# A change to a kernel

A Trainium2 kernel in raw Bass for eight cores. Each change is traced through the code before it is run; then its result is given, and at the end why.

## The inputs

From the reference program:

~~~python
kernel_name = 'mk_recurrent_d1_jaxref_1024_d7847b'
def setup_inputs(seed: int = 0):
    np.random.seed(seed)
    _w = jnp.asarray
    def _L0_attn_setup():
        import jax, jax.numpy as jnp
        import numpy as np
        D_MODEL, D_STATE, EXPAND = (1024, 64, 2)
        D_INNER = EXPAND * D_MODEL
        BATCH, SEQ = (4, 2048)
        def _scan_recurrence(a, b):
            def combine(e1, e2):
                a1, b1 = e1
                a2, b2 = e2
                return (a1 * a2, a2 * b1 + b2)
            _, h = jax.lax.associative_scan(combine, (a, b), axis=1)
            return h
        key = jax.random.key(seed)
        ks = jax.random.split(key, 7)
        s = lambda *d: 1.0 / np.sqrt(d[0])
        x = jax.random.normal(ks[0], (BATCH, SEQ, D_MODEL), dtype=jnp.float32)
        W_in = jax.random.normal(ks[1], (D_MODEL, 2 * D_INNER), dtype=jnp.float32) * s(D_MODEL)
        W_xp = jax.random.normal(ks[2], (D_INNER, 2 * D_STATE + 1), dtype=jnp.float32) * s(D_INNER)
        W_B = jax.random.normal(ks[3], (D_STATE, D_INNER), dtype=jnp.float32) * s(D_STATE)
        W_C = jax.random.normal(ks[4], (D_STATE, D_INNER), dtype=jnp.float32) * s(D_STATE)
        W_out = jax.random.normal(ks[5], (D_INNER, D_MODEL), dtype=jnp.float32) * s(D_INNER)
        D = jnp.ones((D_INNER,), dtype=jnp.float32)
        A_log = jnp.asarray(np.log(0.01), dtype=jnp.float32)
        return {'x': x, 'W_in': W_in, 'W_xp': W_xp, 'W_B': W_B, 'W_C': W_C, 'W_out': W_out, 'D': D, 'A_log': A_log}
    _L0_attn_in = _L0_attn_setup()
    def _L0_ffn_setup():
        import jax, jax.numpy as jnp
        import numpy as np
        TOP_K = 2
        key = jax.random.key(seed)
        ks = jax.random.split(key, 7)
        B_, S, D, F, E, R = (2, 2048, 1024, 4096, 4, 4)
        x = jax.random.normal(ks[0], (B_, S, D), dtype=jnp.float32)
        Wg = jax.random.normal(ks[1], (E, D), dtype=jnp.float32) * (1.0 / np.sqrt(D))
        bg = jnp.zeros((E,), dtype=jnp.float32)
        Wi = jax.random.normal(ks[2], (F, D), dtype=jnp.float32) * (1.0 / np.sqrt(D))
        Wo = jax.random.normal(ks[3], (D, F), dtype=jnp.float32) * (1.0 / np.sqrt(F))
        A = jax.random.normal(ks[4], (E, R, D), dtype=jnp.float32) * (1.0 / np.sqrt(D))
        Bm = jax.random.normal(ks[5], (E, F, R), dtype=jnp.float32) * 0.01
        return {'x': x, 'Wg': Wg, 'bg': bg, 'Wi': Wi, 'Wo': Wo, 'A': A, 'B': Bm}
    _L0_ffn_in = _L0_ffn_setup()
    _d = {
        "L0_attn_x": _L0_attn_in["x"],
        "L0_attn_W_in": _L0_attn_in["W_in"],
        "L0_attn_W_xp": _L0_attn_in["W_xp"],
        "L0_attn_W_B": _L0_attn_in["W_B"],
        "L0_attn_W_C": _L0_attn_in["W_C"],
        "L0_attn_W_out": _L0_attn_in["W_out"],
        "L0_attn_D": _L0_attn_in["D"],
        "L0_attn_A_log": _L0_attn_in["A_log"],
        "L0_ffn_Wg": _L0_ffn_in["Wg"],
        "L0_ffn_bg": _L0_ffn_in["bg"],
        "L0_ffn_Wi": _L0_ffn_in["Wi"],
        "L0_ffn_Wo": _L0_ffn_in["Wo"],
        "L0_ffn_A": _L0_ffn_in["A"],
        "L0_ffn_B": _L0_ffn_in["B"],
    }
    _x0 = _d["L0_attn_x"]
    _d["L0_attn_x"] = jax.random.normal(jax.random.fold_in(jax.random.key(seed), 1), (8, 4096, 1024), dtype=_x0.dtype)
    del _x0
    return _d
~~~

## The kernel

This version passes the check below. Parts that the changes do not touch are left out, as marked.

~~~python
import contextlib
import numpy as np
import ml_dtypes
import concourse.bass as bass
import concourse.mybir as mybir
from concourse.bass_utils import run_bass_kernel_spmd
F32 = mybir.dt.float32
BF16 = mybir.dt.bfloat16
AF = mybir.ActivationFunctionType
ALU = mybir.AluOpType
AX = mybir.AxisListType
S = 4096
DM = 1024
DI = 2048
DS = 64
FF = 4096
NE = 4
KC = DM // 128
MC = DI // 128
T = 512
NT = S // T
NB = T // 128
NG = 8
SET_EXP_LN = 6
SET_SILU = 18
AT_L2 = 4
AT_TR = (12, 20)
AT_LOW = 25
AT_GATE = 29
AT_SPREAD = 10
AT_FOLD = 12
AT_BC0 = 12
def build_program():
    nc = bass.Bass("TRN2", target_bir_lowering=False, dynamic_dma_scratch_size=8192)
    bfnp = ml_dtypes.bfloat16
    def din(name, shape):
        return nc.dram_tensor(name, shape, F32, kind="ExternalInput").ap()
    x_d = din("x", [S, DM])
    wi_d = din("wi", [NG * 2, 128, KC * 256])
    wo_d = din("wo", [16, 128, 4 * 512])
    win_d = din("w_in", [MC, 128, 2 * KC * 128])
    wout_d = din("w_out", [4, 128, 4 * DM])
    wbc_d = din("w_bc", [128, DI])
    wint_d = din("w_int", [KC, 128, MC * 128])
    wxp_d = din("w_xp", [128, MC * 129])
    apad_d = din("a_pad", [128, KC * 128])
    bstk_d = din("b_stk", [128, NG * 128])
    bg_d = din("bg", [128, NE])
    dcol_d = din("dcol", [128, MC])
    alog_d = din("a_log", [128, 1])
    out_d = nc.dram_tensor("out", [S, DM], F32, kind="ExternalOutput").ap()
    xnT_d = nc.dram_tensor("xnT", [NT, 128, KC * T], BF16, kind="Internal").ap()
    g_d = nc.dram_tensor("g", [S, DM], BF16, kind="Internal").ap()
    idb_d = nc.inline_tensor(np.eye(128, dtype=bfnp), name="c_idb").ap()
    sel = np.zeros((128, NE), np.float32)
    sel[16:16 + NE] = np.eye(NE)
    sel_d = nc.inline_tensor(sel, name="c_sel").ap()
    rank_d = nc.inline_tensor(np.tile(np.arange(NE, 0, -1, dtype=np.float32), (128, NB)), name="c_rank").ap()
    def load_act_set(e, setid):
        e.add_instruction(mybir.InstLoadActFuncSet(
            name=nc.get_next_instruction_name(), act_func_set_id=setid, ins=[], outs=[]))
    es = contextlib.ExitStack()
    with es:
        def sem(name):
            return es.enter_context(nc.semaphore(name))
        idb = es.enter_context(nc.sbuf_tensor("idb", [128, 128], BF16))
        selt = es.enter_context(nc.sbuf_tensor("selt", [128, NE], F32))
        rank = es.enter_context(nc.sbuf_tensor("rank", [128, NB * NE], F32))
        bgr = es.enter_context(nc.sbuf_tensor("bgr", [128, NE], F32))
        dcol = es.enter_context(nc.sbuf_tensor("dcol_s", [128, MC], F32))
        alog = es.enter_context(nc.sbuf_tensor("alog", [128, 1], F32))
        nacol = es.enter_context(nc.sbuf_tensor("nacol", [128, 1], F32))
        epsc = es.enter_context(nc.sbuf_tensor("epsc", [128, 1], F32))
        hcar = es.enter_context(nc.sbuf_tensor("hcar", [128, MC], F32))
        stat = [es.enter_context(nc.sbuf_tensor(f"stat{i}", [128, 12], F32)) for i in range(2)]
        mv = es.enter_context(nc.sbuf_tensor("mv", [128, 2 * NB], F32))
        lnv = es.enter_context(nc.sbuf_tensor("lnv", [128, NB], F32))
        rstd = es.enter_context(nc.sbuf_tensor("rstd", [128, NB], F32))
        def small(name, n):
            return es.enter_context(nc.sbuf_tensor(name, [128, n], F32))
# ... lines 81 to 84 left out
        arena = es.enter_context(nc.sbuf_tensor("arena", [128, 219168], mybir.dt.uint8))
        base = nc.sbuf_base - 219168
        top = [base]
        def region(n):
            at = top[0]
            top[0] += n
            return at
        def at(name, n, dt, addr):
            return nc.alloc_sbuf_tensor_at(name, [128, n], dt, offset=addr)
        r_wi, r_wo0, r_wo1, r_h = region(65536), region(32768), region(32768), region(32768)
        r_xnt, r_x, r_xn, r_mx = region(8192), region(8192), region(4128), region(4096)
        r_r1, r_v2, r_g = region(4096), region(4096), region(4096)
        r_ba, r_low, r_l, r_w, r_ex = region(4096), region(2048), region(2048), region(2048), region(8192)
        assert top[0] - base <= 219168, top[0] - base
        Wi = at("Wi", 32768, BF16, r_wi)
        Wo = at("Wo", 32768, BF16, r_wo0)
        h = at("h", FF // 128 * T, BF16, r_h)
        xnT = at("xnT_s", KC * T, BF16, r_xnt)
        xb = [at(f"xb{i}", DM, F32, r_x + 4096 * i) for i in range(2)]
        xh = [at(f"xh{i}", DM, F32, r_h + 4096 * i) for i in range(NB)]
        xnb = [at(f"xnb{i}", DM, BF16, r_xn + 2048 * i) for i in range(2)]
        m1x, mdx, w1x, w2x = (at(n, NB * 128, BF16, r_mx + 1024 * i)
                              for i, n in enumerate(("m1x", "mdx", "w1x", "w2x")))
        r1 = [at(f"r1_{i}", 1024, BF16, r_r1 + 2048 * i) for i in range(2)]
        v2 = [at(f"v2_{i}", 1024, BF16, r_v2 + 2048 * i) for i in range(2)]
        gout = at("gout", NB * 512, BF16, r_g)
        Bstk = at("Bstk", NG * 128, BF16, r_ba)
        Apad = at("Apad", KC * 128, BF16, r_ba + 2048)
        lowsb = at("lowsb", T, F32, r_low)
        L1 = at("L1", T, BF16, r_l)
        LD = at("LD", T, BF16, r_l + 1024)
# ... lines 116 to 120 left out
        WproD = at("WproD", KC * 128, BF16, r_mx + 2048)
        W_in = at("W_in", 32768, BF16, r_wi)
        W_out = at("W_out", 16384, BF16, r_wo0)
        ybf = [at(f"ybf{i}", MC * T, BF16, r_wo1 + 16384 * i) for i in range(2)]
# ... lines 125 to 128 left out
        szs = [at(f"szs{i}", T, BF16, r_h + 28672 + 1024 * i) for i in range(4)]
        xo = [at(f"xo{i}", DM, F32, a) for i, a in enumerate((r_x, r_x + 4096, r_mx, r_xnt))]
        bx = [at(f"bx{i}", T, F32, r_r1 + 2048 * i) for i in range(2)]
        hb = [at(f"hb{i}", T, F32, r_v2 + 2048 * i) for i in range(2)]
        t1 = [at(f"t1_{i}", T, F32, r_g + 2048 * i) for i in range(2)]
        WBC = at("WBC", DI, BF16, r_ba)
        arep = [at("arep0", T, F32, r_low), at("arep1", T, F32, r_l)]
        bcr = [at(f"bcr{i}", T, BF16, r_w + 1024 * i) for i in range(2)]
        rl = at("rl", T, F32, r_ex)
        la = at("la", T, F32, r_ex + 2048)
        gi = [at(f"gi{i}", DM, BF16, a) for i, a in enumerate((r_ex + 4096, r_ex + 6144, r_xnt + 4096, r_xnt + 6144))]
        tmp = [at("tmp0", T, F32, r_xn), at("tmp1", T, F32, r_xn + 2048)]
        PS = es.enter_context(nc.psum_tensor("ps", [128, 4096], F32))
        def bank(i):
            return PS[:, 512 * i:512 * (i + 1)]
# ... lines 144 to 150 left out
        s_x = [sem("s_x0"), sem("s_x1")]
        s_eps = sem("s_eps")
        s_zero = sem("s_zero")
        s_st = sem("s_st")
        s_mv = sem("s_mv")
        s_ln = sem("s_ln")
        s_rs = sem("s_rs")
        s_xn = sem("s_xn")
        s_tr = sem("s_tr")
        s_xt = sem("s_xt")
        s_xst = sem("s_xst")
        s_low = sem("s_low")
        s_lsb = sem("s_lsb")
        s_gt = sem("s_gt")
        s_gc = sem("s_gc")
        s_dif = sem("s_dif")
        s_m2 = sem("s_m2")
        s_ex = sem("s_ex")
        s_mx = sem("s_mx")
# ... lines 170 to 172 left out
        s_tile = sem("s_tile")
        s_upq = sem("s_upq")
        s_r1 = sem("s_r1")
        s_v1 = sem("s_v1")
# ... lines 177 to 208 left out
        s_gi = [sem(f"s_gi{i}") for i in range(4)]
        s_os = [sem(f"s_os{i}") for i in range(4)]
        def place(m):
            return m % 2 if m < NB * NT - 2 else m - (NB * NT - 2) + 2
        with nc.Block() as blk:
            @blk.sync
            def _(sp):
                def load_x(n):
                    sp.dma_start(out=xb[n % 2][:], in_=x_d[n * 128:(n + 1) * 128, :]).then_inc(s_x[n % 2], 16)
                for n in range(NB):
                    sp.dma_start(out=xh[n][:], in_=x_d[n * 128:(n + 1) * 128, :]).then_inc(s_xh[n], 16)
                sp.dma_start(out=idb[:], in_=idb_d).then_inc(s_id, 16)
                for dst, src in ((selt, sel_d), (rank, rank_d), (bgr, bg_d), (dcol, dcol_d), (alog, alog_d)):
                    sp.dma_start(out=dst[:], in_=src).then_inc(s_cst, 16)
                for t in range(NT):
                    sp.wait_ge(s_xt, NB * (t + 1))
                    sp.dma_start(out=xnT_d[t], in_=xnT[:]).then_inc(s_xst, 16)
                    if t + 1 < NT:
                        for b in range(NB):
                            n = NB * (t + 1) + b
                            if n - 2 >= NB:
                                sp.wait_ge(s_xn, n - 1)
                            load_x(n)
                    if t == NT - 1:
                        sp.wait_ge(s_xst, 16 * NT)
                        sp.wait_ge(s_upq, NG * NT)
                        sp.dma_start(out=xnTB[0][:], in_=xnT_d[0]).then_inc(s_xl[0], 16)
                    for half in range(2):
                        sp.wait_ge(s_g, 8 * t + 4 * half + 4)
                        sp.dma_start(out=g_d[t * T:(t + 1) * T, half * 512:(half + 1) * 512]
                                     .rearrange("(b p) d -> p b d", p=128),
                                     in_=gout.rearrange("p (b d) -> p b d", d=512)).then_inc(s_gst, 16)
                def load_xg(m):
                    i = place(m)
                    sp.dma_start(out=xo[i][:], in_=x_d[m * 128:(m + 1) * 128, :]).then_inc(s_xo[i], 16)
                    sp.dma_start(out=gi[i][:], in_=g_d[m * 128:(m + 1) * 128, :]).then_inc(s_gi[i], 16)
                def store(m):
                    i = place(m)
                    sp.wait_ge(s_ox, 2 * m + 2)
                    sp.dma_start(out=out_d[m * 128:(m + 1) * 128, :], in_=xo[i][:]).then_inc(s_os[i], 16)
                sp.wait_ge(s_gst, 16 * 2 * NT)
                sp.wait_ge(s_dn, 8 * NT)
                sp.dma_start(out=xnTB[1][:], in_=xnT_d[1]).then_inc(s_xl[1], 16)
                sp.wait_ge(s_fold, KC)
                load_xg(0)
                load_xg(1)
                for t in range(1, NT):
                    if t + 1 < NT:
                        sp.wait_ge(s_xz, 2 * MC * t)
                        sp.dma_start(out=xnTB[(t + 1) % 2][:], in_=xnT_d[t + 1]).then_inc(s_xl[(t + 1) % 2], 16)
                    for b in range(NB):
                        m = NB * (t - 1) + b
                        store(m)
                        sp.wait_ge(s_os[m % 2], 16 * (m // 2 + 1))
                        load_xg(m + 2)
                    if t == NT - 1:
                        sp.wait_ge(s_xz, 2 * MC * t)
                        sp.wait_ge(s_dlm, NT)
                        load_xg(NB * NT - 2)
                        load_xg(NB * NT - 1)
                for m in range(NB * (NT - 1), NB * NT):
                    store(m)
                sp.wait_ge(s_os[0], 16 * (NB * NT // 2 - 1))
                sp.wait_ge(s_os[1], 16 * (NB * NT // 2 - 1))
                sp.wait_ge(s_os[2], 16)
                sp.wait_ge(s_os[3], 16)
            @blk.gpsimd
            def _(pool):
                def load_wi(i):
                    pool.dma_start(out=Wi[:, i * 2048:(i + 1) * 2048], in_=wi_d[i]).then_inc(s_wi[i], 16)
                for n in range(NB - 1):
                    pool.wait_ge(s_xh[n], 16)
                pool.dma_start(out=Apad[:], in_=apad_d).then_inc(s_ap, 16)
                load_wi(0)
                load_wi(1)
                pool.dma_start(out=Bstk[:], in_=bstk_d).then_inc(s_bst, 16)
                for i in range(2, 16):
                    load_wi(i)
                for i in range(16):
                    pool.dma_start(out=Wo[:, i * 2048:(i + 1) * 2048], in_=wo_d[i]).then_inc(s_wo[i], 16)
                def load_wint(kc):
                    pool.dma_start(out=winT[kc % 2][:], in_=wint_d[kc]).then_inc(s_wit[kc % 2], 16)
                pool.wait_ge(s_tr, NB * NT)
                pool.dma_start(out=Wxp[:], in_=wxp_d).then_inc(s_wxp, 16)
                pool.wait_ge(s_xn, NB * NT)
                load_wint(0)
                load_wint(1)
                for mc in range(MC):
                    if mc % 2 == 0:
                        pool.wait_ge(s_upq, NG * (NT - 1) + mc // 2 + 1)
                    if mc == MC - 2:
                        pool.wait_ge(s_xl[0], 16)
                    pool.dma_start(out=W_in[:, mc * 2048:(mc + 1) * 2048], in_=win_d[mc]).then_inc(s_wi[mc], 16)
                pool.wait_ge(s_tile, 9 * NT)
                pool.dma_start(out=WBC[:], in_=wbc_d).then_inc(s_wbc, 16)
                for kc in range(2, KC):
                    pool.wait_ge(s_fold, kc - 1)
                    load_wint(kc)
                pool.wait_ge(s_dn, 8 * (NT - 1) + 4)
                for i in range(4):
                    pool.dma_start(out=W_out[:, i * 4096:(i + 1) * 4096], in_=wout_d[i]).then_inc(s_wo[i], 16)
                def softplus(t):
                    pool.wait_ge(s_dl, 4 * t + 4)
                    pool.tensor_tensor(rl[:], rl[:], la[:], op=ALU.add).then_inc(s_spl, 1)
                softplus(0)
                for t in range(NT):
                    for mc in range(MC):
                        n = MC * t + mc
                        if t + 1 < NT:
                            pool.wait_ge(s_hs, n + 1)
                            pool.tensor_copy(hcar[:, mc:mc + 1], hb[n % 2][:, T - 1:T]).then_inc(s_hc, 1)
                        if mc == 9 and t + 1 < NT:
                            softplus(t + 1)
            @blk.tensor
            def _(pe):
                def transposes(n, bk):
                    pe.wait_ge(s_xn, n + 1)
                    pb = bank(bk).bitcast(BF16)
                    for kc in range(KC):
                        mm = pe.transpose(pb[:, kc * 128:(kc + 1) * 128], xnb[n % 2][:, kc * 128:(kc + 1) * 128],
                                          idb[:])
                    mm.then_inc(s_tr, 1)
                def low(t, bk):
                    pe.wait_ge(s_xt, NB * (t + 1))
                    for kc in range(KC):
                        mm = pe.matmul(bank(bk), Apad[:, kc * 128:(kc + 1) * 128], xnT[:, kc * T:(kc + 1) * T],
                                       start=(kc == 0), stop=(kc == KC - 1))
                    mm.then_inc(s_low, 1)
                def gates(t, bk):
                    pe.wait_ge(s_lsb, t + 1)
                    for b in range(NB):
                        mm = pe.matmul(bank(bk)[:, b * NE:(b + 1) * NE], lowsb[:, b * 128:(b + 1) * 128], selt[:],
                                       start=True, stop=True)
                    mm.then_inc(s_gt, 1)
                def spread(t, bks):
                    pe.wait_ge(s_mx, 10 * (t + 1))
                    for src, bk in zip((m1x, mdx, w1x, w2x), bks):
                        for b in range(NB):
                            mm = pe.matmul(bank(bk)[:, b * 128:(b + 1) * 128], src[:, b * 128:(b + 1) * 128], idb[:],
                                           start=True, stop=True)
                        mm.then_inc(s_sp, 1)
                def rank_pass(g, src, opens):
                    for q in range(4):
                        mm = pe.matmul(bank(4 * (g % 2) + q), Bstk[32 * q:32 * q + 32, g * 128:(g + 1) * 128],
                                       src[32 * q:32 * q + 32, :], start=(q in opens), stop=(q not in opens),
                                       tile_position=(32 * q, 0), skip_group_check=True)
                    return mm
                def base(t, g, q, opens):
                    if t == 0 and q % 2 == 0:
                        pe.wait_ge(s_wi[2 * g + q // 2], 16)
                    for kc in range(KC):
                        c = (2 * g + q // 2) * 2048 + kc * 256 + (q % 2) * 128
                        mm = pe.matmul(bank(4 * (g % 2) + q), Wi[:, c:c + 128], xnT[:, kc * T:(kc + 1) * T],
                                       start=(opens and kc == 0), stop=(kc == KC - 1), skip_group_check=True)
                    return mm
                def section(t, g):
                    if g > 0:
                        pe.wait_ge(s_r1, 16 * t + 2 * g)
                        mm = rank_pass(g - 1, LD, ())
                    if g < NG:
                        mm = rank_pass(g, L1, () if t == 0 and g == 0 else (2, 3))
                    mm.then_inc(s_tile, 1)
                def up(t):
                    for g in range(NG):
# ... lines 373 to 386 left out
                        if t == 0 and g == 0:
                            base(t, g, 2, True)
                            base(t, g, 3, True).then_inc(s_upq, 1)
                            spread(0, (4, 5, 6, 7))
                            pe.wait_ge(s_l, 2)
                            pe.wait_ge(s_bst, 16)
                            section(t, g)
                        else:
                            section(t, g)
                            base(t, g, 2, False)
                            base(t, g, 3, False).then_inc(s_upq, 1)
                def fold(kc):
                    if kc == 0:
                        pe.wait_ge(s_wxp, 16)
                    pe.wait_ge(s_wit[kc % 2], 16 * (kc // 2 + 1))
                    if kc >= 4:
                        pe.wait_ge(s_fcp, 2 * (kc - 3))
                    for i in range(MC):
                        mm = pe.matmul(bank(4 + kc % 4)[:, 0:129], winT[kc % 2][:, i * 128:(i + 1) * 128],
                                       Wxp[:, i * 129:(i + 1) * 129], start=(i == 0), stop=(i == MC - 1))
                    mm.then_inc(s_fold, 1)
                def raw_bc(t):
                    pe.wait_ge(s_xl[t % 2], 16 * (t // 2 + 1))
                    for kc in range(KC):
                        mm = pe.matmul(bank(0), WproBC[:, kc * 128:(kc + 1) * 128], xnTB[t % 2][:, kc * T:(kc + 1) * T],
                                       start=(kc == 0), stop=(kc == KC - 1))
                    mm.then_inc(s_bcm, 1)
                    for kc in range(KC):
                        mm = pe.matmul(bank(1), WproD[:, kc * 128:(kc + 1) * 128], xnTB[t % 2][:, kc * T:(kc + 1) * T],
                                       start=(kc == 0), stop=(kc == KC - 1))
                    mm.then_inc(s_dlm, 1)
                def down(t):
                    last = t == NT - 1
                    for half in range(2):
                        if half == 0:
                            pe.wait_ge(s_v2, 16 * t + 14)
                        else:
                            if last:
                                pe.wait_ge(s_fcp, 2 * KC)
                            else:
                                pe.wait_ge(s_lsb, t + 2)
                                pe.wait_ge(s_gc, 15 * (t + 1) + 1)
                        for fc in range(32):
                            if half == 0:
                                if fc == AT_L2:
                                    section(t, NG)
                                if not last:
                                    if fc == AT_TR[0]:
                                        pe.wait_ge(s_v2, 16 * t + 16)
                                        transposes(NB * (t + 1), 4)
                                        transposes(NB * (t + 1) + 1, 5)
                                    if fc == AT_TR[1]:
                                        transposes(NB * (t + 1) + 2, 6)
                                        transposes(NB * (t + 1) + 3, 7)
                                    if fc == AT_LOW:
                                        low(t + 1, 4)
                                    if fc == AT_GATE:
                                        gates(t + 1, 5)
                                elif fc >= AT_FOLD and fc % 2 == 0 and (fc - AT_FOLD) // 2 < KC:
                                    if fc == AT_FOLD:
                                        pe.wait_ge(s_v2, 16 * t + 16)
                                    fold((fc - AT_FOLD) // 2)
                                if fc % 2 == 0:
                                    pe.wait_ge(s_h, 16 * t + fc // 2 + 1)
                            else:
                                if fc == AT_SPREAD and not last:
                                    pe.wait_ge(s_g, 8 * t + 4)
                                    spread(t + 1, (0, 1, 2, 3))
                                if fc == AT_BC0 and last:
                                    pe.wait_ge(s_g, 8 * t + 4)
                                    raw_bc(0)
                            if t == 0 and fc % 4 == 0:
                                pe.wait_ge(s_wo[8 * half + fc // 4], 16)
                            for b in range(NB):
                                mm = pe.matmul(bank(4 * half + b), h[:, fc * T + b * 128:fc * T + (b + 1) * 128],
                                               Wo[:, (32 * half + fc) * 512:(32 * half + fc + 1) * 512],
                                               start=(fc == 0), stop=(fc == 31), skip_group_check=True)
                                if fc == 31:
                                    mm.then_inc(s_dn, 1)
                pe.wait_ge(s_id, 16)
# ... lines 467 to 506 left out
                def out_pass(t, u, mc, bk):
                    b, half = u // 2, u % 2
                    return pe.matmul(bank(bk), ybf[t % 2][:, mc * T + b * 128:mc * T + (b + 1) * 128],
                                     W_out[:, mc * DM + half * 512:mc * DM + (half + 1) * 512],
                                     start=(mc == 0), stop=(mc == MC - 1))
                def out_unit(t, u, bk):
                    for mc in range(MC):
                        if u == 0:
                            pe.wait_ge(s_y, MC * t + mc + 1)
                        if t == 0 and u == 0 and mc % 4 == 0:
                            pe.wait_ge(s_wo[mc // 4], 32)
                        mm = out_pass(t, u, mc, bk)
                    mm.then_inc(s_ou, 1)
# ... lines 520 to 547 left out
            def _(dve):
                def stats(n):
                    if n < NB:
                        dve.wait_ge(s_xh[n], 16)
                    else:
                        dve.wait_ge(s_x[n % 2], 16 * ((n - NB) // 2 + 1))
                    src = xh[n] if n < NB else xb[n % 2]
                    for i in range(2):
                        dve.bn_stats(stat[n % 2][:, 6 * i:6 * i + 6], src[:, 512 * i:512 * i + 512]
                                     ).then_inc(s_st, 1)
                    dve.wait_ge(s_st, 2 * n + 2)
                    b = n % NB
                    dve.bn_aggr(mv[:, 2 * b:2 * b + 2], stat[n % 2][:]).then_inc(s_mv, 1)
                def norm(n):
                    dve.wait_ge(s_rs, n + 1)
                    if n >= 2:
                        dve.wait_ge(s_tr, n - 1)
                    src = xh[n] if n < NB else xb[n % 2]
                    dve.tensor_scalar(xnb[n % 2][:], src[:], mv[:, 2 * (n % NB):2 * (n % NB) + 1],
                                      rstd[:, n % NB:n % NB + 1],
                                      op0=ALU.subtract, op1=ALU.mult).then_inc(s_xn, 1)
                gc = [0]
                def chain(inst):
                    gc[0] += 1
                    inst.then_inc(s_gc, 1)
                    dve.wait_ge(s_gc, gc[0])
                def v(t):
                    return t.rearrange("p (b e) -> p b e", e=NE)
                def wide(t):
                    return t[:].unsqueeze(2).broadcast_to([128, NB, NE])
                def gate(t, bk):
                    dve.wait_ge(s_gt, t + 1)
                    if t == 0:
                        dve.wait_ge(s_cst, 16 * 5)
                    chain(dve.tensor_tensor(v(lg), v(bank(bk)[:, 0:NB * NE]),
                                            bgr[:].unsqueeze(1).broadcast_to([128, NB, NE]), op=ALU.add))
                    chain(dve.reduce_max(m1[:].unsqueeze(2), v(lg), axis=AX.X))
                    dve.tensor_tensor(v(dif), v(lg), wide(m1), op=ALU.subtract).then_inc(s_dif, 1)
                    dve.wait_ge(s_dif, t + 1)
                    chain(dve.tensor_scalar(raw[:], dif[:], 0.0, None, op0=ALU.is_ge))
                    chain(dve.tensor_tensor(key[:], raw[:], rank[:], op=ALU.mult))
                    chain(dve.reduce_max(k1[:].unsqueeze(2), v(key), axis=AX.X))
                    chain(dve.tensor_tensor(v(msk1), v(key), wide(k1), op=ALU.is_ge))
                    chain(dve.scalar_tensor_tensor(dif2[:], msk1[:], -1e30, dif[:], op0=ALU.mult, op1=ALU.add))
                    dve.reduce_max(m2[:].unsqueeze(2), v(dif2), axis=AX.X).then_inc(s_m2, 1)
                    dve.wait_ge(s_m2, t + 1)
                    chain(dve.tensor_tensor(v(raw), v(dif2), wide(m2), op=ALU.is_ge))
                    chain(dve.tensor_tensor(key[:], raw[:], rank[:], op=ALU.mult))
                    chain(dve.reduce_max(k2[:].unsqueeze(2), v(key), axis=AX.X))
                    chain(dve.tensor_tensor(v(msk2), v(key), wide(k2), op=ALU.is_ge))
                    chain(dve.tensor_tensor(msk2[:], msk2[:], msk1[:], op=ALU.subtract))
                    dve.wait_ge(s_ex, 2 * t + 2)
                    chain(dve.reduce_sum(ssum[:].unsqueeze(2), v(exv), axis=AX.X))
                    chain(dve.reciprocal(w1c[:], ssum[:]))
                    chain(dve.tensor_tensor(w2c[:], e2[:], w1c[:], op=ALU.mult))
                    for src, dst in ((msk1, m1x), (msk2, mdx)):
                        for q in range(4):
                            dve.tensor_copy(
                                dst.rearrange("p (b c) -> p b c", c=128)[:, :, 32 * q:32 * q + 16]
                                .rearrange("p b (e r) -> p b e r", r=4),
                                v(src).unsqueeze(3).broadcast_to([128, NB, NE, 4])).then_inc(s_mx, 1)
                    for src, dst in ((w1c, w1x), (w2c, w2x)):
                        dve.tensor_copy(dst.rearrange("p (b c) -> p b c", c=128),
                                        src[:].unsqueeze(2).broadcast_to([128, NB, 128])).then_inc(s_mx, 1)
                def masked(t, bks):
                    if t > 0:
                        dve.wait_ge(s_tile, 9 * t)
                    dve.wait_ge(s_lsb, t + 1)
                    for i, dst in enumerate((L1, LD)):
                        dve.wait_ge(s_sp, 4 * t + i + 1)
                        dve.tensor_tensor(dst[:], bank(bks[i]), lowsb[:], op=ALU.mult).then_inc(s_l, 1)
                def first(t, g, pr):
                    n = 16 * t + 2 * g + pr
                    dve.wait_ge(s_r1, n + 1)
                    if g == 0 and pr == 0:
                        dve.wait_ge(s_wr, 2 * (t + 1))
                        if t > 0:
                            dve.wait_ge(s_dn, 8 * t)
                    dve.tensor_tensor(h[:, (4 * g + 2 * pr) * T:(4 * g + 2 * pr + 2) * T].rearrange("p (c t) -> p c t", t=T),
                                      r1[pr].rearrange("p (c t) -> p c t", t=T),
                                      w1r[:].unsqueeze(1).broadcast_to([128, 2, T]), op=ALU.mult).then_inc(s_v1, 1)
                def second(t, g):
                    for pr in range(2):
                        n = 16 * t + 2 * g + pr
                        dve.wait_ge(s_tile, 9 * t + g + 2)
                        if n >= 2:
                            dve.wait_ge(s_h, n - 1)
                        b0 = 4 * (g % 2) + 2 * pr
                        dve.scalar_tensor_tensor(v2[pr].rearrange("p (c t) -> p c t", t=T),
                                                 PS[:, 512 * b0:512 * b0 + 1024].rearrange("p (c t) -> p c t", t=T), 0.0,
                                                 w2r[:].unsqueeze(1).broadcast_to([128, 2, T]),
                                                 op0=ALU.max, op1=ALU.mult).then_inc(s_v2, 1)
                    for pr in range(2):
                        n = 16 * t + 2 * g + pr
                        hp = h[:, (4 * g + 2 * pr) * T:(4 * g + 2 * pr + 2) * T]
                        dve.wait_ge(s_v2, n + 1)
                        dve.wait_ge(s_v1, n + 1)
                        dve.tensor_tensor(hp, hp, v2[pr][:], op=ALU.add).then_inc(s_h, 1)
# ... lines 646 to 659 left out
                for t in range(NT):
                    nxt = NB * (t + 1)
                    more = t + 1 < NT
                    for g in range(NG):
                        if g > 0:
                            second(t, g - 1)
                        first(t, g, 0)
                        if more and g in (1, 2, 5, 6):
                            stats(nxt + (1, 2, 5, 6).index(g))
                        if more and g in (3, 4):
                            norm(nxt + g - 3)
                        first(t, g, 1)
                    second(t, NG - 1)
                    if more:
                        norm(nxt + 2)
                        norm(nxt + 3)
                        gate(t + 1, 5)
                        masked(t + 1, (0, 1))
                for kc in range(KC):
                    dve.wait_ge(s_fold, kc + 1)
                    pf = bank(4 + kc % 4)
                    dve.tensor_copy(WproBC[:, kc * 128:(kc + 1) * 128], pf[:, 1:129]).then_inc(s_fcp, 1)
                    dve.tensor_copy(WproD[:, kc * 128:(kc + 1) * 128], pf[:, 0:1].broadcast_to([128, 128])
                                    ).then_inc(s_fcp, 1)
                N = MC * NT
                def unit(t, u, bk):
# ... lines 686 to 690 left out
                    if u % 2 == 0:
                        dve.wait_ge(s_gi[i], 16 * (m // 2 + 1 if i < 2 else 1))
                        dve.wait_ge(s_xo[i], 16 * (m // 2 + 1 if i < 2 else 1))
                    if k >= 2:
                        dve.wait_ge(s_ox, k - 1)
# ... lines 696 to 699 left out
                for n in range(N + 2):
                    t, mc = divmod(n, MC)
                    if n <= N and n % 2 == 0 and n // 2 >= 9:
                        k = n // 2 - 9
                        unit(k // 8, k % 8, 7)
                    if n < N:
                        dve.wait_ge(s_bce, 4 * (n // 2) + (1 if n % 2 == 0 else 3))
                        dve.wait_ge(s_xze, 2 * n + 1)
                        dve.tensor_tensor(bx[n % 2][:], Bsb[n % 4][:], xis[n % 4][:], op=ALU.mult).then_inc(s_bx, 1)
# ... lines 709 to 717 left out
                    if 1 <= n <= N:
                        k = n - 1
                        dve.wait_ge(s_hs, k + 1)
                        dve.wait_ge(s_bce, 4 * (k // 2) + (2 if k % 2 == 0 else 4))
                        if k >= 2:
                            dve.wait_ge(s_y, k - 1)
                        elif k == 0:
                            dve.wait_ge(s_gst, 16 * 2 * NT)
                        dve.tensor_tensor(t1[k % 2][:], Csb[k % 4][:], hb[k % 2][:], op=ALU.mult).then_inc(s_ch, 1)
                    if n < N:
# ... lines 728 to 734 left out
                        dve.tensor_tensor_scan(hb[n % 2][:], arep[t % 2][:], bx[n % 2][:],
                                               0.0 if t == 0 else hcar[:, mc:mc + 1], op0=ALU.mult, op1=ALU.add
                                               ).then_inc(s_hs, 1)
                    if 1 <= n <= N:
# ... lines 739 to 744 left out
            @blk.scalar
            def _(act):
                def inv_std(n):
                    act.wait_ge(s_mv, n + 1)
                    b = n % NB
                    act.activation(lnv[:, b:b + 1], mv[:, 2 * b + 1:2 * b + 2], AF.Ln, bias=epsc[:]).then_inc(s_ln, 1)
                    act.wait_ge(s_ln, n + 1)
                    act.activation(rstd[:, b:b + 1], lnv[:, b:b + 1], AF.Exp, scale=-0.5).then_inc(s_rs, 1)
                def evict_xnT(n, bk):
                    t, b = divmod(n, NB)
                    act.wait_ge(s_tr, n + 1)
                    if t > 0:
                        act.wait_ge(s_xst, 16 * t)
                    act.activation(xnT.rearrange("p (k t) -> p k t", t=T)[:, :, b * 128:(b + 1) * 128],
                                   bank(bk).bitcast(BF16).rearrange("p (k t) -> p k t", t=128), AF.Identity
                                   ).then_inc(s_xt, 1)
                def evict_low(t, bk):
                    act.wait_ge(s_low, t + 1)
                    if t > 0:
                        act.wait_ge(s_l, 2 * t)
                    act.activation(lowsb[:], bank(bk), AF.Identity).then_inc(s_lsb, 1)
                def exps(t):
                    act.wait_ge(s_dif, t + 1)
                    act.activation(exv[:], dif[:], AF.Exp).then_inc(s_ex, 1)
                    act.wait_ge(s_m2, t + 1)
                    act.activation(e2[:], m2[:], AF.Exp).then_inc(s_ex, 1)
                def weights(t, bks):
                    if t > 0:
                        act.wait_ge(s_v2, 16 * t)
                    for i, dst in enumerate((w1r, w2r)):
                        act.wait_ge(s_sp, 4 * t + 3 + i)
                        act.activation(dst[:], bank(bks[i]), AF.Identity).then_inc(s_wr, 1)
                def first(t, g, pr):
                    n = 16 * t + 2 * g + pr
                    act.wait_ge(s_tile, 9 * t + g + 1)
                    if pr == 1:
                        act.wait_ge(s_upq, NG * t + g + 1)
                    if n >= 2:
                        act.wait_ge(s_v1, n - 1)
                    b0 = 4 * (g % 2) + 2 * pr
                    act.activation(r1[pr][:], PS[:, 512 * b0:512 * b0 + 1024], AF.Relu).then_inc(s_r1, 1)
                def gunits(t, half):
                    k = 2 * t + half
                    if k > 0:
                        act.wait_ge(s_gst, 16 * k)
                    for b in range(NB):
                        act.wait_ge(s_dn, 8 * t + 4 * half + b + 1)
                        act.activation(gout[:, b * 512:(b + 1) * 512], bank(4 * half + b), AF.Silu).then_inc(s_g, 1)
# ... lines 793 to 812 left out
                for b in range(NB - 1):
                    inv_std(b)
                evict_xnT(0, 4)
                inv_std(NB - 1)
                for b in range(1, NB):
                    evict_xnT(b, 4 + b)
                evict_low(0, 4)
                exps(0)
# ... lines 821 to 825 left out
                for t in range(NT):
                    nxt = NB * (t + 1)
                    more = t + 1 < NT
                    for g in range(NG):
                        first(t, g, 0)
                        if more and g in (2, 3, 6, 7):
                            inv_std(nxt + (2, 3, 6, 7).index(g))
                        first(t, g, 1)
                    if more:
                        for b in range(NB):
                            evict_xnT(nxt + b, 4 + b)
                        evict_low(t + 1, 4)
                        exps(t + 1)
                    load_act_set(act, SET_SILU)
                    gunits(t, 0)
                    if more:
                        weights(t + 1, (2, 3))
                    else:
                        act.wait_ge(s_nac, 2)
                        delta(0)
# ... lines 846 to 868 left out
_NC_CACHE = {}
def kernel(L0_attn_x, L0_attn_W_in, L0_attn_W_xp, L0_attn_W_B, L0_attn_W_C,
           L0_attn_W_out, L0_attn_D, L0_attn_A_log, L0_ffn_Wg, L0_ffn_bg,
           L0_ffn_Wi, L0_ffn_Wo, L0_ffn_A, L0_ffn_B):
    f32 = np.float32
    def c(a):
        return np.ascontiguousarray(a, f32)
    x = c(np.asarray(L0_attn_x, f32))
    W_in = np.asarray(L0_attn_W_in, f32)
    W_xp = np.asarray(L0_attn_W_xp, f32)
    W_out = np.asarray(L0_attn_W_out, f32)
    Wg = np.asarray(L0_ffn_Wg, f32)
    Am = np.asarray(L0_ffn_A, f32)
    Bm = np.asarray(L0_ffn_B, f32)
    wi = c(np.asarray(L0_ffn_Wi, f32).T.reshape(KC, 128, 16, 256).transpose(2, 1, 0, 3)).reshape(16, 128, -1)
    wo = c(np.asarray(L0_ffn_Wo, f32).T.reshape(8, 4, 128, 2, 512).transpose(3, 0, 2, 1, 4)).reshape(16, 128, -1)
    win = c(W_in.reshape(KC, 128, 2, MC, 128).transpose(3, 1, 2, 0, 4)).reshape(MC, 128, -1)
    wout = c(W_out.reshape(4, 4, 128, DM).transpose(0, 2, 1, 3)).reshape(4, 128, -1)
    wbc = c(np.concatenate([np.asarray(L0_attn_W_B, f32), np.asarray(L0_attn_W_C, f32)], 0))
    wint = c(W_in[:, :DI].reshape(KC, 128, MC, 128).transpose(0, 3, 2, 1)).reshape(KC, 128, -1)
    wxp = c(W_xp.reshape(MC, 128, 129).transpose(1, 0, 2)).reshape(128, -1)
    a_cols = np.zeros((DM, 128), f32)
    b_rows = np.zeros((128, NG, 128), f32)
    for q in range(4):
        for e in range(NE):
            for r in range(4):
                a_cols[:, 32 * q + 4 * e + r] = Am[e, r]
                b_rows[32 * q + 4 * e + r] = Bm[e, :, r].reshape(NG, 4, 128)[:, q]
    a_cols[:, 16:16 + NE] = Wg.T
    a_pad = c(a_cols.reshape(KC, 128, 128).transpose(1, 0, 2)).reshape(128, -1)
    bg = c(np.tile(np.asarray(L0_ffn_bg, f32).reshape(1, NE), (128, 1)))
    dcol = c(np.asarray(L0_attn_D, f32).reshape(MC, 128).T)
    a_log = c(np.tile(np.asarray(L0_attn_A_log, f32).reshape(1, 1), (128, 1)))
    key = "v2"
    if key not in _NC_CACHE:
        _NC_CACHE[key] = build_program()
    nc = _NC_CACHE[key]
    shared = dict(wi=wi, wo=wo, w_in=win, w_out=wout, w_bc=wbc, w_int=wint, w_xp=wxp, a_pad=a_pad,
                  b_stk=c(b_rows.reshape(128, -1)), bg=bg, dcol=dcol, a_log=a_log)
    in_maps = [dict(x=c(x[i]), **shared) for i in range(8)]
    res = run_bass_kernel_spmd(nc, in_maps, core_ids=list(range(8)))
    return np.stack([res.results[i]["out"] for i in range(8)], axis=0)
~~~

## The check

Each version is built for the chip and then run in the instruction-level simulator with its race detector on. The run must end, and the outputs must be finite and agree with the reference within bounds. A version can fail by a data race, a semaphore race, a deadlock, NaN or inf, wrong values, a read of memory that it has not written, or a refusal by the build. The simulator fills memory that was never written with NaN and refuses most reads of bytes that still belong to an earlier tile. The race detector takes semaphore waits and drains, with what follows from them, as order. Queue order serves between TensorE's matmuls and transposes, except in the row-tile case below; on another engine it does not order a compute instruction's write after an earlier compute instruction's read, whatever the distance. It also counts as data races, when nothing orders them, two engines on one PSUM bank and 32-partition quadrant, reads included; two matmuls from different row tiles of one tiling mode into one bank and quadrant; and two Pool instructions in which different Q7 cores both read or both write the same 16 partitions, the cores being counted from each operand's start partition. A wait on an engine's compute instruction covers its earlier compute instructions. Most reads of SBUF or PSUM bytes last written under another tensor's name are refused, padding included.

## Change 1, to the kernel above

~~~diff
--- before.py
+++ after.py
@@ -24,7 +24,6 @@
 SET_EXP_LN = 6
 SET_SILU = 18
 AT_L2 = 4
-AT_TR = (12, 20)
 AT_LOW = 25
 AT_GATE = 29
 AT_SPREAD = 10
@@ -50,6 +49,7 @@
     alog_d = din("a_log", [128, 1])
     out_d = nc.dram_tensor("out", [S, DM], F32, kind="ExternalOutput").ap()
     xnT_d = nc.dram_tensor("xnT", [NT, 128, KC * T], BF16, kind="Internal").ap()
+    xq_d = nc.dram_tensor("xq_d", [2, 128, DM], BF16, kind="Internal").ap()
     g_d = nc.dram_tensor("g", [S, DM], BF16, kind="Internal").ap()
     idb_d = nc.inline_tensor(np.eye(128, dtype=bfnp), name="c_idb").ap()
     sel = np.zeros((128, NE), np.float32)
@@ -102,6 +102,7 @@
         xnT = at("xnT_s", KC * T, BF16, r_xnt)
         xb = [at(f"xb{i}", DM, F32, r_x + 4096 * i) for i in range(2)]
         xh = [at(f"xh{i}", DM, F32, r_h + 4096 * i) for i in range(NB)]
+        xq = [at(f"xq{i}", DM, BF16, r_ex + 4096 + 2048 * i) for i in range(2)]
         xnb = [at(f"xnb{i}", DM, BF16, r_xn + 2048 * i) for i in range(2)]
         m1x, mdx, w1x, w2x = (at(n, NB * 128, BF16, r_mx + 1024 * i)
                               for i, n in enumerate(("m1x", "mdx", "w1x", "w2x")))
@@ -157,6 +158,8 @@
         s_rs = sem("s_rs")
         s_xn = sem("s_xn")
         s_tr = sem("s_tr")
+        s_xs = [sem("s_xs0"), sem("s_xs1")]
+        s_xq = [sem("s_xq0"), sem("s_xq1")]
         s_xt = sem("s_xt")
         s_xst = sem("s_xst")
         s_low = sem("s_low")
@@ -215,20 +218,35 @@
             def _(sp):
                 def load_x(n):
                     sp.dma_start(out=xb[n % 2][:], in_=x_d[n * 128:(n + 1) * 128, :]).then_inc(s_x[n % 2], 16)
+                def quarters(n):
+                    sp.wait_ge(s_xn, n + 1)
+                    if n - 2 >= NB:
+                        sp.wait_ge(s_tr, n - 1)
+                    sp.dma_start(out=xq_d[n % 2], in_=xnb[n % 2][:]).then_inc(s_xs[n % 2], 16)
+                    sp.wait_ge(s_xs[n % 2], 16 * ((n - NB) // 2 + 1))
+                    for j in range(4):
+                        sp.dma_start(out=xq[n % 2][32 * j:32 * j + 32, :].rearrange("r (a c) -> r a c", c=256),
+                                     in_=xq_d[n % 2][:, 256 * j:256 * j + 256].rearrange("(a r) c -> r a c", r=32)
+                                     ).then_inc(s_xq[n % 2], 16)
                 for n in range(NB):
                     sp.dma_start(out=xh[n][:], in_=x_d[n * 128:(n + 1) * 128, :]).then_inc(s_xh[n], 16)
                 sp.dma_start(out=idb[:], in_=idb_d).then_inc(s_id, 16)
                 for dst, src in ((selt, sel_d), (rank, rank_d), (bgr, bg_d), (dcol, dcol_d), (alog, alog_d)):
                     sp.dma_start(out=dst[:], in_=src).then_inc(s_cst, 16)
                 for t in range(NT):
-                    sp.wait_ge(s_xt, NB * (t + 1))
+                    if t == 0:
+                        sp.wait_ge(s_xt, NB)
+                    else:
+                        sp.wait_ge(s_tr, NB * (t + 1))
                     sp.dma_start(out=xnT_d[t], in_=xnT[:]).then_inc(s_xst, 16)
                     if t + 1 < NT:
                         for b in range(NB):
                             n = NB * (t + 1) + b
                             if n - 2 >= NB:
-                                sp.wait_ge(s_xn, n - 1)
+                                quarters(n - 2)
                             load_x(n)
+                        quarters(NB * (t + 2) - 2)
+                        quarters(NB * (t + 2) - 1)
                     if t == NT - 1:
                         sp.wait_ge(s_xst, 16 * NT)
                         sp.wait_ge(s_upq, NG * NT)
@@ -288,7 +306,8 @@
                     pool.dma_start(out=Wo[:, i * 2048:(i + 1) * 2048], in_=wo_d[i]).then_inc(s_wo[i], 16)
                 def load_wint(kc):
                     pool.dma_start(out=winT[kc % 2][:], in_=wint_d[kc]).then_inc(s_wit[kc % 2], 16)
-                pool.wait_ge(s_tr, NB * NT)
+                pool.wait_ge(s_xs[0], 16 * (NB * (NT - 1) // 2))
+                pool.wait_ge(s_xs[1], 16 * (NB * (NT - 1) // 2))
                 pool.dma_start(out=Wxp[:], in_=wxp_d).then_inc(s_wxp, 16)
                 pool.wait_ge(s_xn, NB * NT)
                 load_wint(0)
@@ -329,7 +348,10 @@
                                           idb[:])
                     mm.then_inc(s_tr, 1)
                 def low(t, bk):
-                    pe.wait_ge(s_xt, NB * (t + 1))
+                    if t == 0:
+                        pe.wait_ge(s_xt, NB)
+                    else:
+                        pe.wait_ge(s_tr, NB * (t + 1))
                     for kc in range(KC):
                         mm = pe.matmul(bank(bk), Apad[:, kc * 128:(kc + 1) * 128], xnT[:, kc * T:(kc + 1) * T],
                                        start=(kc == 0), stop=(kc == KC - 1))
@@ -431,14 +453,8 @@
                                 if fc == AT_L2:
                                     section(t, NG)
                                 if not last:
-                                    if fc == AT_TR[0]:
+                                    if fc == AT_LOW:
                                         pe.wait_ge(s_v2, 16 * t + 16)
-                                        transposes(NB * (t + 1), 4)
-                                        transposes(NB * (t + 1) + 1, 5)
-                                    if fc == AT_TR[1]:
-                                        transposes(NB * (t + 1) + 2, 6)
-                                        transposes(NB * (t + 1) + 3, 7)
-                                    if fc == AT_LOW:
                                         low(t + 1, 4)
                                     if fc == AT_GATE:
                                         gates(t + 1, 5)
@@ -560,12 +576,27 @@
                     dve.bn_aggr(mv[:, 2 * b:2 * b + 2], stat[n % 2][:]).then_inc(s_mv, 1)
                 def norm(n):
                     dve.wait_ge(s_rs, n + 1)
-                    if n >= 2:
+                    if NB <= n - 2:
+                        dve.wait_ge(s_xs[n % 2], 16 * ((n - 2 - NB) // 2 + 1))
+                    elif n >= 2:
                         dve.wait_ge(s_tr, n - 1)
                     src = xh[n] if n < NB else xb[n % 2]
-                    dve.tensor_scalar(xnb[n % 2][:], src[:], mv[:, 2 * (n % NB):2 * (n % NB) + 1],
+                    xo_, xi_ = xnb[n % 2][:], src[:]
+                    if n < NB:
+                        xo_ = xnb[n % 2].rearrange("p (k j c) -> p j k c", j=4, c=32)
+                        xi_ = src.rearrange("p (j k c) -> p j k c", j=4, c=32)
+                    dve.tensor_scalar(xo_, xi_, mv[:, 2 * (n % NB):2 * (n % NB) + 1],
                                       rstd[:, n % NB:n % NB + 1],
                                       op0=ALU.subtract, op1=ALU.mult).then_inc(s_xn, 1)
+                def turn(n):
+                    t, b = divmod(n, NB)
+                    dve.wait_ge(s_xq[n % 2], 64 * ((n - NB) // 2 + 1))
+                    if b == 0:
+                        dve.wait_ge(s_xst, 16 * t)
+                        dve.wait_ge(s_upq, NG * t)
+                    dve.transpose(xnT.rearrange("p (k t) -> p k t", t=T)[:, :, b * 128:(b + 1) * 128]
+                                  .rearrange("p k (a r) -> p a k r", r=32),
+                                  xq[n % 2].rearrange("p (a k c) -> p a k c", a=4, c=32)).then_inc(s_tr, 1)
                 gc = [0]
                 def chain(inst):
                     gc[0] += 1
@@ -672,7 +703,11 @@
                     second(t, NG - 1)
                     if more:
                         norm(nxt + 2)
+                        turn(nxt)
                         norm(nxt + 3)
+                        turn(nxt + 1)
+                        turn(nxt + 2)
+                        turn(nxt + 3)
                         gate(t + 1, 5)
                         masked(t + 1, (0, 1))
                 for kc in range(KC):
@@ -751,10 +786,8 @@
                     act.wait_ge(s_ln, n + 1)
                     act.activation(rstd[:, b:b + 1], lnv[:, b:b + 1], AF.Exp, scale=-0.5).then_inc(s_rs, 1)
                 def evict_xnT(n, bk):
-                    t, b = divmod(n, NB)
+                    b = n % NB
                     act.wait_ge(s_tr, n + 1)
-                    if t > 0:
-                        act.wait_ge(s_xst, 16 * t)
                     act.activation(xnT.rearrange("p (k t) -> p k t", t=T)[:, :, b * 128:(b + 1) * 128],
                                    bank(bk).bitcast(BF16).rearrange("p (k t) -> p k t", t=128), AF.Identity
                                    ).then_inc(s_xt, 1)
@@ -832,8 +865,6 @@
                             inv_std(nxt + (2, 3, 6, 7).index(g))
                         first(t, g, 1)
                     if more:
-                        for b in range(NB):
-                            evict_xnT(nxt + b, 4 + b)
                         evict_low(t + 1, 4)
                         exps(t + 1)
                     load_act_set(act, SET_SILU)
@@ -880,7 +911,9 @@
     Wg = np.asarray(L0_ffn_Wg, f32)
     Am = np.asarray(L0_ffn_A, f32)
     Bm = np.asarray(L0_ffn_B, f32)
-    wi = c(np.asarray(L0_ffn_Wi, f32).T.reshape(KC, 128, 16, 256).transpose(2, 1, 0, 3)).reshape(16, 128, -1)
+    W_in = W_in.reshape(4, KC, 32, 2 * DI).transpose(1, 0, 2, 3).reshape(DM, 2 * DI)
+    Wi_T = np.asarray(L0_ffn_Wi, f32).T.reshape(4, KC, 32, FF).transpose(1, 0, 2, 3).reshape(DM, FF)
+    wi = c(Wi_T.reshape(KC, 128, 16, 256).transpose(2, 1, 0, 3)).reshape(16, 128, -1)
     wo = c(np.asarray(L0_ffn_Wo, f32).T.reshape(8, 4, 128, 2, 512).transpose(3, 0, 2, 1, 4)).reshape(16, 128, -1)
     win = c(W_in.reshape(KC, 128, 2, MC, 128).transpose(3, 1, 2, 0, 4)).reshape(MC, 128, -1)
     wout = c(W_out.reshape(4, 4, 128, DM).transpose(0, 2, 1, 3)).reshape(4, 128, -1)
@@ -895,6 +928,7 @@
                 a_cols[:, 32 * q + 4 * e + r] = Am[e, r]
                 b_rows[32 * q + 4 * e + r] = Bm[e, :, r].reshape(NG, 4, 128)[:, q]
     a_cols[:, 16:16 + NE] = Wg.T
+    a_cols = a_cols.reshape(4, KC, 32, 128).transpose(1, 0, 2, 3).reshape(DM, 128)
     a_pad = c(a_cols.reshape(KC, 128, 128).transpose(1, 0, 2)).reshape(128, -1)
     bg = c(np.tile(np.asarray(L0_ffn_bg, f32).reshape(1, NE), (128, 1)))
     dcol = c(np.asarray(L0_attn_D, f32).reshape(MC, 128).T)
~~~

### Trace

1. The diff, hunk by hunk.
 - `AT_TR` is removed. DRAM `xq_d` [2,128,1024] bf16 is added.
 - `xq[0..1]` are placed at r_ex+4096 and r_ex+6144, 2048 bytes each.
 - Semaphores `s_xs[2]` and `s_xq[2]` are added.
 - SP gains `quarters(n)`: xnb to xq_d, then four DMAs into xq. It is called for n-2 inside the load loop, and twice more after it. The xnT store waits `s_tr` for t>0.
 - Pool: Wxp waits both `s_xs` at 224.
 - PE: `low` waits `s_tr`, and transposes for t>0 are gone.
 - DVE: `norm` waits `s_xs` and permutes columns for n<4. `turn` writes xnT and raises `s_tr`.
 - ACT: evictions for t>0 are gone.
 - Host: rows of W_in, Wi and the A/Wg columns are permuted.

2. Do the layouts agree? The quarter DMA j puts xq_d row 32a+r, columns 256j+cc, at xq[32j+r, 256a+cc]. With cc=32k+c, a 32x32 block transpose writes xnT[32j+c, k, 128b+32a+r], which holds feature 256j+32k+c. The host's `reshape(4, KC, 32, ...).transpose(1, 0, 2, 3)` puts that same feature at row 128k+32j+c. For n<4, `norm` writes position (k j c) from (j k c), so the PE transpose gives the same order. wint, win, wi and a_pad are all formed from permuted arrays. Values agree.

3. Operands. The DVE transpose reads and writes SBUF bf16 in 32-wide blocks, 1024 elements per partition on both sides, with three free dims. The Trainium skill describes 32x32 blocks going to SBUF. SBUF DMA patterns take partitions from dim 0 (32 rows from 32j), and later dims stay within the row. Both are legal. The xq bytes fit the 8192-byte r_ex region, so there is no growth. Lines 116 to 120 are left out, so any tenant of r_ex there is unseen; gi[0] and gi[1], printed at those bytes, load only after `s_fold` KC.

4. PSUM banks after the removal. `low(t+1, 4)` keeps `pe.wait_ge(s_v2, 16 * t + 16)`, so banks 4 to 7 have been read. `gates` in bank 5 comes after it. The old `s_xst` guard in `evict_xnT` moves to `turn` as `dve.wait_ge(s_xst, 16 * t)`, and `dve.wait_ge(s_upq, NG * t)` covers the PE's reads of xnT. Closed.

5. First trip, SP t=0.
 - n=4 and n=5 only load.
 - n=6 calls quarters(4): `s_xn`>=5, store, `s_xs[0]`>=16, four DMAs, `s_xq[0]` to 64.
 - n=7 calls quarters(5) likewise on slot 1.
 - After the loop come `quarters(NB * (t + 2) - 2)` = quarters(6) and quarters(7). quarters(6) waits `s_tr`>=5 (turn(4)), stores, brings `s_xs[0]` to 32, waits 16*((6-4)//2+1)=32, and `s_xq[0]` reaches 128.
 
 DVE: norm(6) waits `s_xs[0]`>=16, turn(4) waits 64, norm(7), turn(5), turn(6) waits 128, turn(7). Each has a producer, so t=0 does not stall. PE reaches `low(1)` at `s_tr`=8.

6. Middle trip, SP t=1. After `s_tr`>=8 and the xnT store, b=0 gives n=8. The line is `if n - 2 >= NB: quarters(n - 2)`, and 6>=4 holds, so quarters(6) is issued again. n=9 issues quarters(7) again. Does anything skip it? The condition looks only at NB, so at every t>=1 the b=0 and b=1 trips repeat the two tail calls of the trip before.

7. The repeated quarters(6) in detail. `s_xn`>=7 and `s_tr`>=5 are already met. `sp.dma_start(out=xq_d[n % 2], in_=xnb[n % 2][:])` issues a second store to xq_d[0]. The next wait is `s_xs[0]`>=32, and the value is already 32 from the first call. It therefore passes before this new store has landed. The four DMAs that read xq_d[0] start at once beside the DMA that writes it. The Trainium skill says a DMA that reads what an earlier one writes is ordered only by its completion semaphore, even on one queue. Nothing here waits for 48. This is a write and a read of the same DRAM bytes without order, reached on every schedule. Equal bytes being rewritten does not supply an order.

8. The effect on xnb[0]. norm(8) waits `s_xs[0]`>=16*((8-2-4)//2+1)=32, also met by the first call. Its source needs load_x(8), issued after the repeated store but not after its completion. So the `s_xs` wait does not order norm(8)'s write to xnb[0] after the repeated store's read.

9. The counts drift further. The repeat brings `s_xs[0]` towards 48 and `s_xq[0]` to 192. quarters(8) waits `s_xs[0]`>=48, which the repeated store alone can meet. turn(10) waits 64*((10-4)//2+1)=256, which is met once the four DMAs of block 8 are in, so it may read token block 8 while the real DMAs of block 10 write xq[0]. Wrong values would follow too, and Pool's 224 for Wxp arrives early. These all come later than step 7.

10. Could a deadlock precede this? At t=1 every wait in the repeated call is already met, and at t=0 the order of step 5 drains. The mixed producers of `s_tr` (PE for 4, DVE for the rest) are ordered, since turn(4) waits `s_xst` 16, which follows `s_xt` 4, which follows the four PE increments. No stall or earlier semaphore fault appears.

11. Weighing. The earliest and certain fault is the repeated quarters(6) at SP t=1: its xq_d[0] store and its own four reads are unordered because the wait value was met by the earlier call. The xq races and the semaphore ambiguity on `s_xs` rank after it. The forecast is a data race, with a semaphore race as the lesser alternative.

Verdict before the run: it fails with a data race (chance of passing: 3 in 100).

### Result

The version failed with a data race.

~~~text
RaceCondition: Single-core race (core 0)
READ(xq_d) without proper synchronization with prior op WRITE(xq_d) that updates s_xs0 to 48, but this READ only waited on s_xs0 >= 32. Both are SDMA packets (numbered per (queue, engine) ring, over the whole run, in the order their producers registered them): prior is packets on HWDGE queue of SP (qSPDynamicHW) engines 0,1,2,3,4,5,6,7,8,9,10,11,12,13,14,15 (#38 on engine 0); current is packets on HWDGE queue of SP (qSPDynamicHW) engines 0,1,2,3,4,5,6,7,8,9,10,11,12,13,14,15 (#39 on engine 0): the two DMAs spray these bytes over their engines differently (or the simulator does not know which e [cut]
Prior Instruction I-180 :  SP DMACopy out=[dt.bfloat16@xq_d_set:[[1024, 128], [1, 1024]]] in=[dt.bfloat16@xnb0_55_set:[[1024, 128], [1, 1024]]] queue=qSPDynamicHW mode=Copy oob_is_err=True cce_op=AluOpType.bypass single_packet=False ant_dge_precooked=True  update:S[s_xs0]+=16
Current Instruction I-182 :  SP DMACopy out=[dt.bfloat16@xq0_53_set:[[1024, 32], [256, 4], [1, 256]]] in=[dt.bfloat16@xq_d_set:[[1024, 32], [32768, 4], [1, 256]]] queue=qSPDynamicHW mode=Copy oob_is_err=True cce_op=AluOpType.bypass single_packet=False ant_dge_precooked=True  update:S[s_xq0]+=16
~~~

## Trying a fix

Step 7 found it: the READ of `xq_d` (I-182) waited only on `s_xs0` >= 32, while the repeated `quarters(6)` store (I-180) raises it to 48. Each token block must be issued once; guarding by `b >= 2` also cures the drifts of steps 8 and 9.

~~~diff
--- before.py
+++ after.py
@@ -243,5 +243,5 @@
                         for b in range(NB):
                             n = NB * (t + 1) + b
-                            if n - 2 >= NB:
+                            if b >= 2:
                                 quarters(n - 2)
                             load_x(n)
~~~

Each block now gets one call, so both `s_xs` end at 224 and every 16 and 64 count matches its block. Loads at b=0 and b=1 lose no guard: the previous trip's tail calls already waited `s_xn` for those `xb` slots. `s_tr` orders reuse of `xq_d` and `xq`, and no wait cycle is seen. What remains is later code never reached before: an unseen tenant of `r_ex`, an omitted wait on `s_xt`, or wrong values. Chance of passing: 85 in 100.

The patched version passed the check.

The completed run confirms the cure: one call per block lets each `s_xs` and `s_xq` wait count its own DMAs, so the program itself changes. It adds no order, and every part of the change stays. The loads at b=0 and b=1 rest on the `s_xn` waits of the previous trip's tail calls. The printed lines show no second place to mend. The patched version was not run on a chip.

## Why change 1 failed

The deciding rule is that one queue does not order a DMA reading what an earlier DMA wrote, while a wait for that DMA's full completion count does; the Trainium skill's DMA page states it. Before the change the same guard covered only `sp.wait_ge(s_xn, n - 1)`, and a wait may be repeated without harm, while repeating a DMA that raises a counted semaphore is unsafe unless the later counts include it.

A chip could be harmed. The repeated store rewrites equal bytes. But the surplus counts let `quarters(8)` read `xq_d` before its own store has landed, and let `turn(10)` pass before block 10 has landed (not run).

The trace in hindsight. The forecast was right. Steps 6 and 7 decided it: the guard repeats the call, and the wait inside it is met by the earlier one.

Step 9 named further faults, on `xq[0]` and the counts. The patched version has none of them, since all come from the surplus call. The reported race bears out step 10, since no stall came before it. The completed run of the patched version answers, for the simulator only, step 3's questions about the transpose operands and unseen tenants of r_ex (lines 116 to 120). Neither is settled for a chip.

To carry over. When a software-pipelined DMA helper with waits computed from its block number gains tail calls after a loop, list the block numbers issued across the next outer trip and check that each occurs once. A repeated block meets its completion wait through the earlier call's count.
